# A change to a kernel

A Trainium2 kernel in raw Bass. Each change is traced through the code before it is run; then its result is given, and at the end why.

## The inputs

The reference program's inputs, by name, type and shape:

~~~text
x: float32 [6250, 256]
src: int32 [200000]
dst: int32 [200000]
edge_type_8: int32 [200000]
edge_weight: float32 [200000]
L0_gnn_weight: float32 [256, 256]
L0_ffn_Wr: float32 [256, 8]
L0_ffn_br: float32 [8]
L0_ffn_W1: float32 [8, 256, 512]
L0_ffn_b1: float32 [8, 512]
L0_ffn_W2: float32 [8, 512, 256]
L0_ffn_b2: float32 [8, 256]
L0_ffn_gamma: float32 [256]
L0_ffn_beta: float32 [256]
L1_gnn_W: float32 [8, 256, 256]
L1_gnn_W_root: float32 [256, 256]
L1_gnn_bias: float32 [256]
L1_ffn_gate_w: float32 [256, 8]
L1_ffn_gate_b: float32 [8]
L1_ffn_W1: float32 [8, 256, 512]
L1_ffn_b1: float32 [8, 512]
L1_ffn_W2: float32 [8, 512, 256]
L1_ffn_b2: float32 [8, 256]
~~~

## The kernel

This version passes the check below. Parts that the changes do not touch are left out, as marked.

~~~python
from contextlib import ExitStack
import concourse.bass as bass
from concourse import mybir
P = 128
N = 6250
D = 256
KD = D // P
NT = 50
NP = NT * P
NB = NT // 2
TOK = 2 * P
EDGES = 200000
GE = 4 * P
NG = 392
RINGS = (4, 8)
TURNS = NG // RINGS[1]
TYPE_RING = 2
R = 8
NE = 8
F = 512
KF = F // P
GW = D + R
EPS = 1e-5
PAD_NODE = N
CAPACITY = float(-(-N * 5 // (4 * NE)))
ALU = mybir.AluOpType
ACT = mybir.ActivationFunctionType
AX = mybir.AxisListType
# ... lines 29 to 31 left out
def gnn_ffn_two_layers(nc, x, src, dst, typ, wgt, dst_flat, typ_flat, W_gnn0, Wr, br, W1_0, b1_0, W2_0, b2_0,
                       gamma, beta, W_rel, W_root, bias1, gate_w, gate_b, W1_1, b1_1, W2_1, b2_1, out):
    table0 = nc.dram_tensor("table0", (NP, D), F32, kind="Internal").ap()
    table1 = nc.dram_tensor("table1", (NP * R, D), F32, kind="Internal").ap()
    x2_dram = nc.dram_tensor("x2_dram", (NP, D), F32, kind="Internal").ap()
    range_dram = nc.dram_tensor("range_dram", (NG, 2), I32, kind="Internal").ap()
    def tiles_of(t):
        return t.rearrange("(t p) d -> p t d", p=P)
    ctx = ExitStack()
    with ctx:
        def sem(name):
            return ctx.enter_context(nc.semaphore(name))
        def sb(name, shape, dt=F32, scope=ctx):
            return scope.enter_context(nc.sbuf_tensor(name, shape, dt))
        wx = sb("wx", [P, 2 * NE * KD * F])
        X = wx[:, 0:NT * D].rearrange("p (t d) -> p t d", t=NT)
# ... lines 48 to 51 left out
        W1e = wx[:, 0:NE * KD * F].rearrange("p (e k f) -> p e k f", e=NE, k=KD)
# ... lines 53 to 79 left out
        turns = sb("turns", [1, NB + 1], I32)
# ... lines 81 to 107 left out
        with ExitStack() as middle:
# ... lines 109 to 124 left out
            Y = sb("Y", [P, 4, 2 * D], F32, middle)
# ... lines 126 to 128 left out
        with ExitStack() as last:
# ... lines 130 to 132 left out
            TT = sb("TT", [3 * R, 2, 4, P], BF16, last)
            q = sb("q", [P, 2, D], F32, last)
            x2in = q
            qT = sb("qT", [P, KD, TOK], F32, last)
            qh = sb("qh", [P, 2, KF, TOK], F32, last)
# ... lines 138 to 140 left out
            b2e = sb("b2e", [NE, D], F32, last)
            logits = sb("logits", [P, 2, NE], F32, last)
            gs = sb("gs", [P, 6, 2, NE], F32, last)
            gcol = sb("gcol", [P, 2, 2], F32, last)
            cwS = sb("cwS", [P, 2, NE], F32, last)
            cwT = sb("cwT", [NE, 2, P], F32, last)
# ... lines 147 to 150 left out
        bank = [ctx.enter_context(nc.psum_tensor(f"bank{i}", [P, 512], F32)) for i in range(8)]
# ... lines 152 to 164 left out
        seg = [{n: sem(f"{n}{layer}") for n in "idx scaled S mm added Sx mmx W Wx TT".split()} for layer in range(2)]
        def group_range(eng, g):
            lo = eng.value_load(tile_range[0:1, bass.ds(g * 2, 1)], min_val=0, max_val=NT - 1)
            hi = eng.value_load(tile_range[0:1, bass.ds(g * 2 + 1, 1)], min_val=0, max_val=NT - 1)
            return lo, hi
        def pool_gather(pool, layer):
            G, table, ring, sg = (G0, G1)[layer], (table0, table1)[layer], RINGS[layer], seg[layer]
            with pool.Fori(0, NG // ring) as i:
                for k in range(ring):
                    pool.wait_ge(sg["added"], i * ring + (k + 1)).then_inc(s["pool_passed"], 1)
                    pool.wait_ge(sg["idx"], i * ring + (k + 1)).then_inc(s["pool_passed"], 1)
                    for j in range(4):
                        pool.indirect_dma_start(
                            G[:, k, j, 0:D], None, table[:, :],
                            bass.IndirectOffsetOnAxis(ap=idx_slot[:, k, j:j + 1], axis=0),
                        ).then_inc(gathered[layer][k], 16)
        def act_first_rows(layer):
            for k in range(RINGS[layer]):
                nc.scalar.copy(idx_slot[:, k, :], (src_i, idx1)[layer][:, 4 * k:4 * k + 4]).then_inc(seg[layer]["idx"], 1)
        def act_turn(act, layer, i):
            idx, ring, sg = (src_i, idx1)[layer], RINGS[layer], seg[layer]
            for k in range(ring):
                g = i * ring + k
                act.wait_ge(gathered[layer][k], i * 64 + 64)
                nc.scalar.copy(idx_slot[:, k, :], idx[:, bass.ds((g + ring) * 4, 4)]).then_inc(sg["idx"], 1)
                if layer == 0:
                    for j in range(4):
                        last = nc.scalar.activation(G0[:, k, j, 0:D], G0[:, k, j, 0:D], ACT.Copy,
                                                    scale=w_e[:, bass.ds(g * 4 + j, 1)])
                    last.then_inc(sg["scaled"], 1)
        def dve_turn(dve, layer, i):
            S, ring, sg = (S0, S1)[layer], RINGS[layer], seg[layer]
            width = (GW, D)[layer]
            def one_hot(g, t, slot, inverse_counts, ps):
                dve.drain()
                nc.vector.tensor_scalar(rel_node[:, :], dst_f[:, bass.ds(g * 4, 4)], tile_base[:, bass.ds(t, 1)],
                                        None, ALU.subtract)
                dve.drain()
                if layer == 0:
                    return nc.vector.tensor_tensor(
                        S[:, slot, :, :], iota[:, :].unsqueeze(1).to_broadcast([P, 4, P]),
                        rel_node[:, :].unsqueeze(2).to_broadcast([P, 4, P]), ALU.is_equal)
                inverse_counts()
                for j in range(4):
                    last = nc.vector.scalar_tensor_tensor(
                        out=S[:, slot, j, :], in0=iota[:, :], scalar=rel_node[:, j:j + 1],
                        in1=ps[:, j * P:(j + 1) * P], op0=ALU.is_equal, op1=ALU.mult)
                return last
            def types(k):
                if layer == 0:
                    return nc.vector.tensor_tensor(
                        G0[:, k, :, D:GW], iota8[:, :].unsqueeze(1).to_broadcast([P, 4, R]),
                        typ_f[:, bass.ds((i * ring + k) * 4, 4)].unsqueeze(2).to_broadcast([P, 4, R]), ALU.is_equal)
                dve.wait_ge(rows_in[k % TYPE_RING], i * (16 * (ring // TYPE_RING)) + 16 * (k // TYPE_RING + 1))
                return nc.vector.tensor_scalar(TT[:, k % 2, :, :].rearrange("p j e -> p (j e)"),
                                               typ_rows[:, k % TYPE_RING, :], lane8[0:3 * R, :], None,
                                               ALU.is_equal).then_inc(sg["TT"], 1)
            def add(ps, t):
                rows = acc[:, bass.ds(t, 1), 0:width].rearrange("p a d -> p (a d)")
                return nc.vector.tensor_tensor(rows, rows, ps[:, 0:width], ALU.add)
            los = []
            types(0)
            for k in range(ring + 1):
                if k < ring:
                    g = i * ring + k
                    lo, hi = group_range(dve, g)
                    los.append(lo)
                    if k + 1 < ring:
                        types(k + 1)
                    one_hot(g, lo, k % 2, lambda: dve.wait_ge(sg["W"], i * ring + (k + 1)),
                            bank[3 + k % 2]).then_inc(sg["S"], 1)
                    with dve.If(hi > lo):
                        with dve.Fori(lo + 1, hi + 1) as t:
                            dve.reg_add(extra_dve, extra_dve, 1)
                            n = dve.snap(extra_dve, min_val=1, max_val=NG * NT)
                            dve.wait_ge(sg["mm"], g + 1).then_inc(s["dve_passed"], 1)
                            one_hot(g, t, k % 2, lambda: dve.wait_ge(sg["Wx"], n), bank[5]).then_inc(sg["Sx"], 1)
                            dve.drain()
                            dve.wait_ge(sg["mmx"], n)
                            add(bank[2], t)
                            dve.drain()
                if k >= 1:
                    dve.drain()
                    dve.wait_ge(sg["mm"], i * ring + k)
                    add(bank[(k - 1) % 2], los[k - 1]).then_inc(sg["added"], 1)
        def pe_turn(pe, layer, i):
            G, S, ring, sg = (G0, G1)[layer], (S0, S1)[layer], RINGS[layer], seg[layer]
            width = (GW, D)[layer]
            def inverse_counts(ps, t, slot):
                for j in range(4):
                    last = pe.matmul(ps[:, j * P:(j + 1) * P], TT[:, slot, j, :],
                                     invT[:, bass.ds(t * P, P)], start=True, stop=True)
                return last
            def product(ps, slot, k):
                for j in range(4):
                    last = pe.matmul(ps[:, 0:width], S[:, slot, j, :], G[:, k, j, 0:width],
                                     start=(j == 0), stop=(j == 3))
                return last
            ranges = []
            for k in range(-1, ring):
                if k + 1 < ring:
                    ranges.append(group_range(pe, i * ring + (k + 1)))
                    if layer == 1:
                        pe.wait_ge(sg["TT"], i * ring + (k + 2 + TYPE_RING))
                        inverse_counts(bank[3 + (k + 1) % 2], ranges[-1][0], (k + 1) % 2).then_inc(sg["W"], 1)
                if k < 0:
                    continue
                g = i * ring + k
                lo, hi = ranges[k]
                if layer == 1:
                    pe.wait_ge(gathered[1][k], i * 64 + 64)
                else:
                    pe.wait_ge(sg["scaled"], g + 1)
                pe.wait_ge(sg["S"], g + 1)
                pe.wait_ge(sg["added"], g + (ring - 1))
                product(bank[k % 2], k % 2, k).then_inc(sg["mm"], 1)
                with pe.If(hi > lo):
                    with pe.Fori(lo + 1, hi + 1) as t:
                        pe.reg_add(extra_pe, extra_pe, 1)
                        n = pe.snap(extra_pe, min_val=1, max_val=NG * NT)
                        if layer == 1:
                            inverse_counts(bank[5], t, k % 2).then_inc(sg["Wx"], 1)
                        pe.wait_ge(sg["Sx"], n)
                        product(bank[2], k % 2, k).then_inc(sg["mmx"], 1)
        def turns_of_step(eng, b, turn):
            done = eng.value_load(turns[0:1, bass.ds(b, 1)], min_val=0, max_val=TURNS)
            need = eng.value_load(turns[0:1, bass.ds(b + 1, 1)], min_val=0, max_val=TURNS)
            with eng.If(need > done):
                with eng.Fori(done, need) as i:
                    turn(i)
        def steps(eng, first, both, final):
            first(0)
            with eng.Fori(1, NB) as b:
                both(b)
            final(NB)
        extra_dve = nc.vector.alloc_register("extra_dve")
        extra_pe = nc.tensor.alloc_register("extra_pe")
        block = ctx.enter_context(nc.Block())
        @block.gpsimd
        def _(pool):
            g = nc.gpsimd
            g.memset(ident[:, :], 0.0).then_inc(s["consts"], 1)
            g.memset(ones[:, :], 1.0).then_inc(s["consts"], 1)
            g.memset(minus_half[:, :], -0.5).then_inc(s["consts"], 1)
            for t, step, num, base, lanes in ((iota, 1, P, 0, 0), (iota8, 1, R, 0, 0), (iota_rev, -1, R, R, 0),
                                              (tile_base, P, NT, 0, 0), (lane_i, 0, 1, 0, 1),
                                              (turn1, 1, TURNS, 1, 0), (bound, 2, NB, 1, 0)):
                g.iota(t[:, :], pattern=[[step, num]], base=base, channel_multiplier=lanes,
                       allow_small_or_imprecise_dtypes=True).then_inc(s["consts"], 1)
            pool.wait_ge(s["consts"], 10)
            g.affine_select(out=ident[:, :], in_=ident[:, :], compare_op=ALU.not_equal, fill=1.0, base=0,
                            pattern=[[-1, P]], channel_multiplier=1).then_inc(s["consts"], 1)
            pool.wait_ge(s["table0_stats"], 1)
            g.tensor_tensor(rstd[:, :], var_eps[:, :], minus_half[:, :], ALU.pow).then_inc(s["table0_rstd"], 1)
            pool.wait_ge(s["table0_out"], 16)
            pool_gather(pool, 0)
            pool.wait_ge(s["x1_stats"], 1)
            g.tensor_tensor(rstd[:, :], var_eps[:, :], minus_half[:, :], ALU.pow).then_inc(s["x1_rstd"], 1)
            with pool.Fori(0, NB) as b:
                for n, var, out_sem in ((0, s["ln1_var"], s["ln1_rstd"]), (1, s["ln2_var"], s["ln2_rstd"])):
                    pool.wait_ge(var, b + 1)
                    g.tensor_tensor(ln_rs[:, n, :], ln_ve[:, n, :], minus_half[:, 0:2], ALU.pow).then_inc(out_sem, 1)
            for r in range(4):
                pool.wait_ge(y_out[r], 16 * (NT + 1))
            pool_gather(pool, 1)
        @block.sync
        def _(sp):
            for r in range(4):
                sp.sem_inc(y_out[r], 16)
            sp.sem_inc(s["o_out"], 16)
# ... lines 335 to 377 left out
            for e in range(NE):
                sp.dma_start(W1e[:, e, :, :], W1_1[e].rearrange("(k p) f -> p k f", p=P)).then_inc(s["experts_in"], 16)
                sp.dma_start(W2e[:, e, :, :], W2_1[e].rearrange("(k p) d -> p k d", p=P)).then_inc(s["experts_in"], 16)
            for r in range(4):
                sp.wait_ge(y_out[r], 16 * (NT + 1))
            sp.dma_start(gw[:, :, :], gate_w.rearrange("(k p) n -> p k n", p=P)).then_inc(s["last_in"], 16)
            sp.dma_start(gbb[:, :], gate_b.rearrange("(a n) -> a n", a=1).to_broadcast([P, NE])).then_inc(s["last_in"], 16)
            sp.dma_start(b1e[:, :, :], b1_1.rearrange("e p k -> p e k")).then_inc(s["last_in"], 16)
            sp.dma_start(b2e[:, :], b2_1).then_inc(s["last_in"], 16)
            def turn(i):
                for k in range(RINGS[1]):
                    g = i * RINGS[1] + k
                    sp.wait_ge(seg[1]["TT"], g + 1)
                    sp.dma_start(typ_rows[:, k % TYPE_RING, :], typ_flat.rearrange("(a g) -> a g", a=1)
                                 [:, bass.ds(g * GE, GE)].to_broadcast([3 * R, GE])).then_inc(rows_in[k % TYPE_RING], 16)
            def load_x2(b):
                sp.wait_ge(s["qT_ps"], b + 1)
                sp.dma_start(x2in[:, :, :], tiles_of(x2_dram)[:, bass.ds(b * 2, 2), :]).then_inc(s["x2_in"], 16)
            def store(b):
                sp.wait_ge(s["o_ready"], b + 1)
                sp.dma_start(tiles_of(out)[:, bass.ds(b * 2, 2), :], o[:, :, :]).then_inc(s["o_out"], 16)
            for b in range(2):
                turns_of_step(sp, b, turn)
                load_x2(b)
            with sp.Fori(2, NB) as b:
                turns_of_step(sp, b, turn)
                load_x2(b)
                store(b - 2)
            store(NB - 2)
            store(NB - 1)
            sp.wait_ge(s["o_out"], 16 * (NB + 1))
        @block.scalar
        def _(act):
            act.wait_ge(s["edges_in"], 64)
            act_first_rows(0)
            with act.Fori(0, NG // RINGS[0]) as i:
                act_turn(act, 0, i)
            act.wait_ge(seg[0]["added"], NG + RINGS[0])
            with act.Fori(0, NB) as b:
                act.wait_ge(s["aggT_ps"], b + 1)
                nc.scalar.copy(aggS[:, :, :], acc[:, bass.ds(b * 2, 2), 0:D]).then_inc(s["agg_copied"], 1)
            for c in range(7):
# ... lines 420 to 432 left out
            with act.Fori(0, NB) as b:
# ... lines 434 to 444 left out
                for t in range(2):
                    for r in range(4):
                        act.wait_ge(y_out[r], b * 32 + (16 * t + 16))
                        act.wait_ge(s["y_ps"], b * 8 + (4 * t + r + 1))
                        nc.scalar.copy(Y[:, r, :], bank[4 + r % 2][:, :]).then_inc(s["y_sb"], 1)
            act_first_rows(1)
            act.wait_ge(s["last_in"], 64)
            def hidden(b, e):
                for u in range(2):
                    act.wait_ge(s["u1_ps"], b * (2 * NE) + (2 * e + u + 1))
                    for v in range(2):
                        f = 2 * u + v
                        gelu = nc.scalar.activation(qh[:, e % 2, f, :], bank[1 + u][:, v * TOK:(v + 1) * TOK],
                                                    ACT.Gelu, bias=b1e[:, e, f:f + 1])
                    gelu.then_inc(s["u1_sb"], 1)
            def spread(b):
                act.wait_ge(s["x3_var"], b + 1)
                nc.scalar.activation(sd[:, :], sd[:, :], ACT.Sqrt).then_inc(s["x3_sd"], 1)
            def transposed(b):
                act.wait_ge(s["qT_ps"], b + 2)
                nc.scalar.copy(qT[:, :, :].rearrange("p k t -> p (k t)"), bank[0][:, :]).then_inc(s["qT_sb"], 1)
            def step(b, sums=True, experts=True):
                if sums:
                    turns_of_step(act, b, lambda i: act_turn(act, 1, i))
                if experts:
                    hidden(b - 1, 0)
                    hidden(b - 1, 1)
                    act.wait_ge(s["exp_in"], b)
                    nc.scalar.activation(gs[:, 1, :, :], gs[:, 0, :, :], ACT.Exp).then_inc(s["exp_out"], 1)
                if sums:
                    spread(b)
                if experts:
                    for e in range(2, NE):
                        hidden(b - 1, e)
                if sums:
                    transposed(b)
            steps(act, lambda b: step(b, experts=False), step, lambda b: step(b, sums=False))
        @block.tensor
        def _(pe):
            pe.sem_inc(s["aggT_ps"], 1)
            pe.sem_inc(s["qT_ps"], 1)
# ... lines 486 to 491 left out
            def transposes(ps, tiles, count):
                for t in range(2):
                    for k in range(KD):
                        last = pe.transpose(ps[:, (2 * k + t) * P:(2 * k + t + 1) * P], tiles[:, t, k * P:(k + 1) * P],
                                            ident[:, :])
                return last.then_inc(count, 1)
# ... lines 498 to 527 left out
            with pe.Fori(0, NB) as b:
# ... lines 529 to 551 left out
                for t in range(2):
# ... lines 553 to 559 left out
                    for k in range(KD):
                        mm = pe.matmul(bank[6 + t][:, 0:D], hnT[:, k, t * P:(t + 1) * P], Wrel[:, k, R * D:],
                                       start=(k == 0), stop=(k == KD - 1))
                    mm.then_inc(s["root_ps"], 1)
            pe.reg_mov(extra_pe, 0)
            pe.wait_ge(s["last_in"], 64)
            pe.wait_ge(s["experts_in"], 16 * 2 * NE)
            def hidden(b, e):
                for u in range(2):
                    pe.wait_ge(s["u1_sb"], b * (2 * NE) + (2 * e + u + 1))
                    for v in range(2):
                        f = 2 * u + v
                        for k in range(KD):
                            mm = pe.matmul(bank[1 + u][:, v * TOK:(v + 1) * TOK], W1e[:, e, k, f * P:(f + 1) * P],
                                           qT[:, k, :], start=(k == 0), stop=(k == KD - 1))
                    mm.then_inc(s["u1_ps"], 1)
            def output(b, e):
                pe.wait_ge(s["u1_sb"], b * (2 * NE) + (2 * e + 4))
                pe.wait_ge(s["u2_sb"], b * NE + (e + 1))
                for t in range(2):
                    for f in range(KF):
                        mm = pe.matmul(bank[3 + e % 2][:, t * D:(t + 1) * D], qh[:, e % 2, f, t * P:(t + 1) * P],
                                       W2e[:, e, f, :], start=(f == 0), stop=(f == KF - 1))
                mm.then_inc(s["u2_ps"], 1)
            def gated_biases(b):
                pe.wait_ge(s["cw_ready"], b + 1)
                for t in range(2):
                    tr = pe.transpose(bank[7][0:NE, t * P:(t + 1) * P], cwS[:, t, :], ident[:, :])
                tr.then_inc(s["cwT_ps"], 1)
                pe.wait_ge(s["cwT_sb"], b + 1)
                for t in range(2):
                    mm = pe.matmul(bank[6][:, t * D:(t + 1) * D], cwT[:, t, :], b2e[:, :], start=True, stop=True)
                mm.then_inc(s["bias_ps"], 1)
            def logit_products(b):
                pe.wait_ge(s["q_ready"], b + 1)
                transposes(bank[0], q, s["qT_ps"])
                pe.wait_ge(s["qT_sb"], b + 1)
                for t in range(2):
                    for k in range(KD):
                        mm = pe.matmul(bank[7][:, 2 * P + t * NE:2 * P + (t + 1) * NE], qT[:, k, t * P:(t + 1) * P],
                                       gw[:, k, :], start=(k == 0), stop=(k == KD - 1))
                mm.then_inc(s["lg_ps"], 1)
            def step(b, sums=True, experts=True):
                if sums:
                    turns_of_step(pe, b, lambda i: pe_turn(pe, 1, i))
                    summed = pe.value_load(turns[0:1, bass.ds(b + 1, 1)], min_val=0, max_val=TURNS) * RINGS[1]
                else:
                    summed = NG
                if experts:
                    pe.wait_ge(seg[1]["added"], summed + RINGS[1])
                    for e in range(NE + 1):
                        if e < NE:
                            hidden(b - 1, e)
                        if e == 1:
                            gated_biases(b - 1)
                        if e >= 1:
                            output(b - 1, e - 1)
                if sums:
                    logit_products(b)
            steps(pe, lambda b: step(b, experts=False), step, lambda b: step(b, sums=False))
        @block.vector
        def _(dve):
            v = nc.vector
            dve.drain().then_inc(s["y_sb"], 2)
            dve.drain().then_inc(s["root_sb"], 2)
            dve.drain().then_inc(s["u1_sb"], 2)
            dve.drain().then_inc(s["u2_sb"], 2)
            def row_stats(rows, b):
                for t in range(2):
                    v.bn_stats(stats[:, t, :], rows[:, bass.ds(b * 2 + t, 1), 0:D].rearrange("p a d -> p (a d)"))
                dve.drain()
                for t in range(2):
                    v.bn_aggr(mv2[:, t, :], stats[:, t, :])
                dve.drain()
                v.tensor_copy(mv[:, bass.ds(b * 2, 2), :], mv2[:, :, :])
# ... lines 635 to 715 left out
            def softmax(src_row, n):
                v.tensor_reduce(gc[:, 0:1], src_row, AX.X, ALU.max)
                dve.drain()
                v.tensor_scalar(gt[:, 0, :], src_row, gc[:, 0:1], None, ALU.subtract).then_inc(s["soft_in"], 1)
                dve.wait_ge(s["soft_exp"], n)
                v.tensor_reduce(gc[:, 1:2], gt[:, 1, :], AX.X, ALU.add)
                dve.drain()
                v.reciprocal(gc[:, 2:3], gc[:, 1:2])
                dve.drain()
                v.tensor_scalar(gt[:, 3, :], gt[:, 1, :], gc[:, 2:3], None, ALU.mult)
                dve.drain()
# ... lines 727 to 777 left out
            def per_tile(t):
                return t[:, :].unsqueeze(1).to_broadcast([P, 2, D])
# ... lines 780 to 820 left out
            dve.drain().then_inc(seg[1]["added"], RINGS[1])
            dve.drain().then_inc(seg[1]["TT"], TYPE_RING)
            dve.reg_mov(extra_dve, 0)
            dve.wait_ge(s["last_in"], 64)
            def over_experts(col):
                return col.unsqueeze(2).to_broadcast([P, 2, NE])
            rev = iota_rev[:, :].unsqueeze(1).to_broadcast([P, 2, NE])
            def make_gates(b):
                dve.drain()
                dve.wait_ge(s["lg_ps"], b + 1)
                v.tensor_tensor(logits[:, :, :], bank[7][:, 2 * P:2 * P + 2 * NE].rearrange("p (t e) -> p t e", t=2),
                                gbb[:, :].unsqueeze(1).to_broadcast([P, 2, NE]), ALU.add)
                dve.drain()
                v.tensor_reduce(gcol[:, 0, :], logits[:, :, :], AX.X, ALU.max)
                dve.drain()
                v.tensor_tensor(gs[:, 0, :, :], logits[:, :, :], over_experts(gcol[:, 0, :]), ALU.subtract
                                ).then_inc(s["exp_in"], 1)
                dve.wait_ge(s["exp_out"], b + 1)
                v.tensor_reduce(gcol[:, 0, :], gs[:, 1, :, :], AX.X, ALU.add)
                dve.drain()
                v.reciprocal(gcol[:, 1, :], gcol[:, 0, :])
                dve.drain()
                v.tensor_tensor(gs[:, 0, :, :], gs[:, 1, :, :], over_experts(gcol[:, 1, :]), ALU.mult)
                dve.drain()
                v.tensor_copy(gs[:, 1, :, :], gs[:, 0, :, :])
                for n in range(2):
                    dve.drain()
                    v.tensor_reduce(gcol[:, 0, :], gs[:, 1, :, :], AX.X, ALU.max)
                    dve.drain()
                    v.tensor_tensor(gs[:, 2, :, :], gs[:, 1, :, :], over_experts(gcol[:, 0, :]), ALU.is_equal)
                    dve.drain()
                    v.tensor_tensor(gs[:, 2, :, :], gs[:, 2, :, :], rev, ALU.mult)
                    dve.drain()
                    v.tensor_reduce(gcol[:, 1, :], gs[:, 2, :, :], AX.X, ALU.max)
                    dve.drain()
                    v.tensor_tensor(gs[:, 3 + n, :, :], gs[:, 2, :, :], over_experts(gcol[:, 1, :]), ALU.is_equal)
                    dve.drain()
                    v.scalar_tensor_tensor(out=gs[:, 1, :, :], in0=gs[:, 3 + n, :, :], scalar=-4.0, in1=gs[:, 1, :, :],
                                           op0=ALU.mult, op1=ALU.add)
                v.tensor_tensor(gs[:, 3, :, :], gs[:, 3, :, :], gs[:, 4, :, :], ALU.add)
                dve.drain()
                v.tensor_tensor(cwS[:, :, :], gs[:, 3, :, :], gs[:, 0, :, :], ALU.mult).then_inc(s["cw_ready"], 1)
            def norm(b):
                batch = bass.ds(b * 2, 2)
                dve.drain()
                dve.wait_ge(s["x2_in"], b * 16 + 16)
                v.scalar_tensor_tensor(out=acc[:, batch, 0:D], in0=acc[:, batch, 0:D], scalar=0.0, in1=x2in[:, :, :],
                                       op0=ALU.max, op1=ALU.add)
                dve.drain()
                for t in range(2):
                    v.bn_stats(stats[:, t, :], acc[:, bass.ds(b * 2 + t, 1), 0:D].rearrange("p a d -> p (a d)"))
                dve.drain()
                for t in range(2):
                    v.bn_aggr(mv3[:, t, :], stats[:, t, :])
                dve.drain()
                v.tensor_scalar(sd[:, :], mv3[:, :, 1], EPS, None, ALU.add).then_inc(s["x3_var"], 1)
                dve.wait_ge(s["x3_sd"], b + 1)
                v.reciprocal(rs3[:, :], sd[:, :])
                dve.drain()
                for t in range(2):
                    v.tensor_scalar(q[:, t, :], acc[:, bass.ds(b * 2 + t, 1), 0:D].rearrange("p a d -> p (a d)"),
                                    mv3[:, t, 0:1], rs3[:, t:t + 1], ALU.subtract, ALU.mult)
                dve.drain().then_inc(s["q_ready"], 1)
            def experts_sum(b):
                dve.wait_ge(s["cwT_ps"], b + 1)
                v.tensor_copy(cwT[:, :, :], bank[7][0:NE, 0:2 * P].rearrange("p (t c) -> p t c", t=2)
                              ).then_inc(s["cwT_sb"], 1)
                dve.drain()
                dve.wait_ge(s["bias_ps"], b + 1)
                dve.wait_ge(s["o_out"], b * 16 + 16)
                v.tensor_tensor(o[:, :, :], acc[:, bass.ds(b * 2, 2), 0:D],
                                bank[6][:, :].rearrange("p (t d) -> p t d", t=2), ALU.add)
                for e in range(NE):
                    dve.drain()
                    dve.wait_ge(s["u2_ps"], b * NE + (e + 1))
                    for t in range(2):
                        fma = v.scalar_tensor_tensor(out=o[:, t, :], in0=bank[3 + e % 2][:, t * D:(t + 1) * D],
                                                     scalar=cwS[:, t, e:e + 1], in1=o[:, t, :],
                                                     op0=ALU.mult, op1=ALU.add)
                    fma.then_inc(s["u2_sb"], 1)
                dve.drain().then_inc(s["o_ready"], 1)
            def step(b, sums=True, experts=True):
                if sums:
                    turns_of_step(dve, b, lambda i: dve_turn(dve, 1, i))
                if experts:
                    make_gates(b - 1)
                if sums:
                    norm(b)
                if experts:
                    experts_sum(b - 1)
            steps(dve, lambda b: step(b, experts=False), step, lambda b: step(b, sums=False))
def kernel(**inputs):
    import numpy as _np
    import concourse.bacc as _bacc
    from concourse import mybir as _mybir
    from concourse.bass_utils import run_bass_kernel_spmd as _run
    a = {k: _np.ascontiguousarray(v) for k, v in inputs.items()}
    pad = NG * GE - EDGES
    def padded(v, value, more=0):
        return _np.concatenate([v, _np.full(pad + more, value, v.dtype)])
    def by_partition(v):
        return _np.ascontiguousarray(v.reshape(-1, P).T)
    def hidden_bias(v):
        return _np.ascontiguousarray(v.reshape(NE, KF, P).transpose(0, 2, 1))
    dst_flat = padded(a["dst"], PAD_NODE)
    typ_flat = padded(a["edge_type_8"], 0)
    ins = {
        "x": _np.concatenate([a["x"], _np.zeros((NP - N, D), a["x"].dtype)]),
        "src": by_partition(padded(a["src"], 0, RINGS[0] * GE)),
        "dst": by_partition(dst_flat),
        "typ": by_partition(typ_flat),
        "wgt": by_partition(padded(a["edge_weight"], 0)),
        "dst_flat": dst_flat,
        "typ_flat": typ_flat,
        "W_gnn0": a["L0_gnn_weight"],
        "Wr": a["L0_ffn_Wr"],
        "br": a["L0_ffn_br"],
        "W1_0": a["L0_ffn_W1"],
        "b1_0": hidden_bias(a["L0_ffn_b1"]),
        "W2_0": a["L0_ffn_W2"],
        "b2_0": a["L0_ffn_b2"],
        "gamma": a["L0_ffn_gamma"],
        "beta": a["L0_ffn_beta"],
        "W_rel": a["L1_gnn_W"],
        "W_root": a["L1_gnn_W_root"],
        "bias1": a["L1_gnn_bias"],
        "gate_w": a["L1_ffn_gate_w"],
        "gate_b": a["L1_ffn_gate_b"],
        "W1_1": a["L1_ffn_W1"],
        "b1_1": hidden_bias(a["L1_ffn_b1"]),
        "W2_1": a["L1_ffn_W2"],
        "b2_1": a["L1_ffn_b2"],
    }
    nc = _bacc.Bacc("TRN2", target_bir_lowering=False, num_devices=1)
    arrays, args = {}, []
    for name, v in ins.items():
        arrays[f"in_{name}"] = v
        args.append(nc.dram_tensor(f"in_{name}", v.shape, _mybir.dt.from_np(v.dtype), kind="ExternalInput").ap())
    out = nc.dram_tensor("out_0_dram", (NP, D), _mybir.dt.float32, kind="ExternalOutput").ap()
    gnn_ffn_two_layers(nc, *args, out)
    r = _run(nc, [arrays], core_ids=[0])
    return r.results[0]["out_0_dram"][:N]
~~~

## The check

Each version is built for the chip and then run in the instruction-level simulator with its race detector on. The run must end, and the outputs must be finite and agree with the reference within bounds. A version can fail by a data race, a semaphore race, a deadlock, NaN or inf, wrong values, a read of memory that it has not written, or a refusal by the build. The simulator fills memory that was never written with NaN and refuses most reads of bytes that still belong to an earlier tile.

## Change 1, to the kernel above

~~~diff
--- before.py
+++ after.py
@@ -181,10 +181,11 @@
         def act_first_rows(layer):
             for k in range(RINGS[layer]):
                 nc.scalar.copy(idx_slot[:, k, :], (src_i, idx1)[layer][:, 4 * k:4 * k + 4]).then_inc(seg[layer]["idx"], 1)
-        def act_turn(act, layer, i):
+        def act_turn(act, layer, i, units={}):
             idx, ring, sg = (src_i, idx1)[layer], RINGS[layer], seg[layer]
             for k in range(ring):
                 g = i * ring + k
+                run(units, k)
                 act.wait_ge(gathered[layer][k], i * 64 + 64)
                 nc.scalar.copy(idx_slot[:, k, :], idx[:, bass.ds((g + ring) * 4, 4)]).then_inc(sg["idx"], 1)
                 if layer == 0:
@@ -192,7 +193,10 @@
                         last = nc.scalar.activation(G0[:, k, j, 0:D], G0[:, k, j, 0:D], ACT.Copy,
                                                     scale=w_e[:, bass.ds(g * 4 + j, 1)])
                     last.then_inc(sg["scaled"], 1)
-        def dve_turn(dve, layer, i):
+        def run(units, k):
+            for unit in units.get(k, ()):
+                unit()
+        def dve_turn(dve, layer, i, units={}):
             S, ring, sg = (S0, S1)[layer], RINGS[layer], seg[layer]
             width = (GW, D)[layer]
             def one_hot(g, t, slot, inverse_counts, ps):
@@ -232,22 +236,25 @@
                     if k + 1 < ring:
                         types(k + 1)
                     one_hot(g, lo, k % 2, lambda: dve.wait_ge(sg["W"], i * ring + (k + 1)),
-                            bank[3 + k % 2]).then_inc(sg["S"], 1)
+                            bank[2 + k % 2]).then_inc(sg["S"], 1)
+                if k >= 1:
+                    dve.drain()
+                    dve.wait_ge(sg["mm"], i * ring + k)
+                    add(bank[(k - 1) % 2], los[k - 1]).then_inc(sg["added"], 1)
+                if k < ring:
                     with dve.If(hi > lo):
                         with dve.Fori(lo + 1, hi + 1) as t:
                             dve.reg_add(extra_dve, extra_dve, 1)
                             n = dve.snap(extra_dve, min_val=1, max_val=NG * NT)
                             dve.wait_ge(sg["mm"], g + 1).then_inc(s["dve_passed"], 1)
-                            one_hot(g, t, k % 2, lambda: dve.wait_ge(sg["Wx"], n), bank[5]).then_inc(sg["Sx"], 1)
+                            one_hot(g, t, k % 2, lambda: dve.wait_ge(sg["Wx"], n), bank[2 + k % 2]
+                                    ).then_inc(sg["Sx"], 1)
                             dve.drain()
                             dve.wait_ge(sg["mmx"], n)
-                            add(bank[2], t)
+                            add(bank[(k + 1) % 2], t)
                             dve.drain()
-                if k >= 1:
-                    dve.drain()
-                    dve.wait_ge(sg["mm"], i * ring + k)
-                    add(bank[(k - 1) % 2], los[k - 1]).then_inc(sg["added"], 1)
-        def pe_turn(pe, layer, i):
+                run(units, k)
+        def pe_turn(pe, layer, i, units={}):
             G, S, ring, sg = (G0, G1)[layer], (S0, S1)[layer], RINGS[layer], seg[layer]
             width = (GW, D)[layer]
             def inverse_counts(ps, t, slot):
@@ -266,9 +273,10 @@
                     ranges.append(group_range(pe, i * ring + (k + 1)))
                     if layer == 1:
                         pe.wait_ge(sg["TT"], i * ring + (k + 2 + TYPE_RING))
-                        inverse_counts(bank[3 + (k + 1) % 2], ranges[-1][0], (k + 1) % 2).then_inc(sg["W"], 1)
+                        inverse_counts(bank[2 + (k + 1) % 2], ranges[-1][0], (k + 1) % 2).then_inc(sg["W"], 1)
                 if k < 0:
                     continue
+                run(units, k)
                 g = i * ring + k
                 lo, hi = ranges[k]
                 if layer == 1:
@@ -283,20 +291,33 @@
                         pe.reg_add(extra_pe, extra_pe, 1)
                         n = pe.snap(extra_pe, min_val=1, max_val=NG * NT)
                         if layer == 1:
-                            inverse_counts(bank[5], t, k % 2).then_inc(sg["Wx"], 1)
+                            inverse_counts(bank[2 + k % 2], t, k % 2).then_inc(sg["Wx"], 1)
                         pe.wait_ge(sg["Sx"], n)
-                        product(bank[2], k % 2, k).then_inc(sg["mmx"], 1)
-        def turns_of_step(eng, b, turn):
+                        product(bank[(k + 1) % 2], k % 2, k).then_inc(sg["mmx"], 1)
+        def turns_of_step(eng, b, turn, early=None, late=None):
             done = eng.value_load(turns[0:1, bass.ds(b, 1)], min_val=0, max_val=TURNS)
             need = eng.value_load(turns[0:1, bass.ds(b + 1, 1)], min_val=0, max_val=TURNS)
-            with eng.If(need > done):
-                with eng.Fori(done, need) as i:
-                    turn(i)
-        def steps(eng, first, both, final):
-            first(0)
+            if early is None:
+                with eng.If(need > done):
+                    with eng.Fori(done, need) as i:
+                        turn(i, {})
+                return
+            for n, units in enumerate((early, late)):
+                with eng.If(need > done + n):
+                    turn(eng.value_load(turns[0:1, bass.ds(b, 1)], min_val=0, max_val=TURNS - 1 - n) + n, units)
+                with eng.If(done + (n + 1) > need):
+                    alone(units)
+            with eng.If(need > done + 2):
+                with eng.Fori(done + 2, need) as i:
+                    turn(i, {})
+        def alone(units):
+            for k in units:
+                run(units, k)
+        def steps(eng, step):
+            step(0, experts=False)
             with eng.Fori(1, NB) as b:
-                both(b)
-            final(NB)
+                step(b)
+            step(NB, sums=False)
         extra_dve = nc.vector.alloc_register("extra_dve")
         extra_pe = nc.tensor.alloc_register("extra_pe")
         block = ctx.enter_context(nc.Block())
@@ -384,7 +405,7 @@
             sp.dma_start(gbb[:, :], gate_b.rearrange("(a n) -> a n", a=1).to_broadcast([P, NE])).then_inc(s["last_in"], 16)
             sp.dma_start(b1e[:, :, :], b1_1.rearrange("e p k -> p e k")).then_inc(s["last_in"], 16)
             sp.dma_start(b2e[:, :], b2_1).then_inc(s["last_in"], 16)
-            def turn(i):
+            def turn(i, units):
                 for k in range(RINGS[1]):
                     g = i * RINGS[1] + k
                     sp.wait_ge(seg[1]["TT"], g + 1)
@@ -393,18 +414,9 @@
             def load_x2(b):
                 sp.wait_ge(s["qT_ps"], b + 1)
                 sp.dma_start(x2in[:, :, :], tiles_of(x2_dram)[:, bass.ds(b * 2, 2), :]).then_inc(s["x2_in"], 16)
-            def store(b):
-                sp.wait_ge(s["o_ready"], b + 1)
-                sp.dma_start(tiles_of(out)[:, bass.ds(b * 2, 2), :], o[:, :, :]).then_inc(s["o_out"], 16)
-            for b in range(2):
+            with sp.Fori(0, NB) as b:
                 turns_of_step(sp, b, turn)
                 load_x2(b)
-            with sp.Fori(2, NB) as b:
-                turns_of_step(sp, b, turn)
-                load_x2(b)
-                store(b - 2)
-            store(NB - 2)
-            store(NB - 1)
             sp.wait_ge(s["o_out"], 16 * (NB + 1))
         @block.scalar
         def _(act):
@@ -454,7 +466,7 @@
                     act.wait_ge(s["u1_ps"], b * (2 * NE) + (2 * e + u + 1))
                     for v in range(2):
                         f = 2 * u + v
-                        gelu = nc.scalar.activation(qh[:, e % 2, f, :], bank[1 + u][:, v * TOK:(v + 1) * TOK],
+                        gelu = nc.scalar.activation(qh[:, e % 2, f, :], bank[4 + u][:, v * TOK:(v + 1) * TOK],
                                                     ACT.Gelu, bias=b1e[:, e, f:f + 1])
                     gelu.then_inc(s["u1_sb"], 1)
             def spread(b):
@@ -462,23 +474,32 @@
                 nc.scalar.activation(sd[:, :], sd[:, :], ACT.Sqrt).then_inc(s["x3_sd"], 1)
             def transposed(b):
                 act.wait_ge(s["qT_ps"], b + 2)
-                nc.scalar.copy(qT[:, :, :].rearrange("p k t -> p (k t)"), bank[0][:, :]).then_inc(s["qT_sb"], 1)
+                nc.scalar.copy(qT[:, :, :].rearrange("p k t -> p (k t)"), bank[7][:, :]).then_inc(s["qT_sb"], 1)
+            def exps(b):
+                act.wait_ge(s["exp_in"], b + 1)
+                nc.scalar.activation(gs[:, 1, :, :], gs[:, 0, :, :], ACT.Exp).then_inc(s["exp_out"], 1)
+            def store(b):
+                act.wait_ge(s["o_ready"], b + 1)
+                act.dma_start(tiles_of(out)[:, bass.ds(b * 2, 2), :], o[:, :, :]).then_inc(s["o_out"], 16)
             def step(b, sums=True, experts=True):
-                if sums:
-                    turns_of_step(act, b, lambda i: act_turn(act, 1, i))
+                early = {0: [lambda: exps(b - 1), lambda: hidden(b - 1, 0)], 1: [lambda: hidden(b - 1, 1)],
+                         3: [lambda: hidden(b - 1, 2)], 5: [lambda: hidden(b - 1, 3)], 7: [lambda: hidden(b - 1, 4)]}
+                late = {1: [lambda: hidden(b - 1, 5)], 4: [lambda: hidden(b - 1, 6)]}
+                if not experts:
+                    turns_of_step(act, b, lambda i, units: act_turn(act, 1, i))
+                elif sums:
+                    turns_of_step(act, b, lambda i, units: act_turn(act, 1, i, units), early, late)
+                else:
+                    alone(early)
+                    alone(late)
                 if experts:
-                    hidden(b - 1, 0)
-                    hidden(b - 1, 1)
-                    act.wait_ge(s["exp_in"], b)
-                    nc.scalar.activation(gs[:, 1, :, :], gs[:, 0, :, :], ACT.Exp).then_inc(s["exp_out"], 1)
+                    hidden(b - 1, NE - 1)
                 if sums:
                     spread(b)
+                    transposed(b)
                 if experts:
-                    for e in range(2, NE):
-                        hidden(b - 1, e)
-                if sums:
-                    transposed(b)
-            steps(act, lambda b: step(b, experts=False), step, lambda b: step(b, sums=False))
+                    store(b - 1)
+            steps(act, step)
         @block.tensor
         def _(pe):
             pe.sem_inc(s["aggT_ps"], 1)
@@ -570,7 +591,7 @@
                     for v in range(2):
                         f = 2 * u + v
                         for k in range(KD):
-                            mm = pe.matmul(bank[1 + u][:, v * TOK:(v + 1) * TOK], W1e[:, e, k, f * P:(f + 1) * P],
+                            mm = pe.matmul(bank[4 + u][:, v * TOK:(v + 1) * TOK], W1e[:, e, k, f * P:(f + 1) * P],
                                            qT[:, k, :], start=(k == 0), stop=(k == KD - 1))
                     mm.then_inc(s["u1_ps"], 1)
             def output(b, e):
@@ -578,52 +599,61 @@
                 pe.wait_ge(s["u2_sb"], b * NE + (e + 1))
                 for t in range(2):
                     for f in range(KF):
-                        mm = pe.matmul(bank[3 + e % 2][:, t * D:(t + 1) * D], qh[:, e % 2, f, t * P:(t + 1) * P],
+                        mm = pe.matmul(bank[6][:, t * D:(t + 1) * D], qh[:, e % 2, f, t * P:(t + 1) * P],
                                        W2e[:, e, f, :], start=(f == 0), stop=(f == KF - 1))
                 mm.then_inc(s["u2_ps"], 1)
-            def gated_biases(b):
+            def transpose_gates(b):
                 pe.wait_ge(s["cw_ready"], b + 1)
                 for t in range(2):
                     tr = pe.transpose(bank[7][0:NE, t * P:(t + 1) * P], cwS[:, t, :], ident[:, :])
                 tr.then_inc(s["cwT_ps"], 1)
+            def gated_biases(b):
                 pe.wait_ge(s["cwT_sb"], b + 1)
                 for t in range(2):
-                    mm = pe.matmul(bank[6][:, t * D:(t + 1) * D], cwT[:, t, :], b2e[:, :], start=True, stop=True)
+                    mm = pe.matmul(bank[7][:, t * D:(t + 1) * D], cwT[:, t, :], b2e[:, :], start=True, stop=True)
                 mm.then_inc(s["bias_ps"], 1)
+            def transpose_q(b):
+                pe.wait_ge(s["q_ready"], b + 1)
+                transposes(bank[7], q, s["qT_ps"])
             def logit_products(b):
-                pe.wait_ge(s["q_ready"], b + 1)
-                transposes(bank[0], q, s["qT_ps"])
                 pe.wait_ge(s["qT_sb"], b + 1)
                 for t in range(2):
                     for k in range(KD):
-                        mm = pe.matmul(bank[7][:, 2 * P + t * NE:2 * P + (t + 1) * NE], qT[:, k, t * P:(t + 1) * P],
+                        mm = pe.matmul(bank[7][:, t * NE:(t + 1) * NE], qT[:, k, t * P:(t + 1) * P],
                                        gw[:, k, :], start=(k == 0), stop=(k == KD - 1))
                 mm.then_inc(s["lg_ps"], 1)
             def step(b, sums=True, experts=True):
+                def h(e):
+                    return lambda: hidden(b - 1, e)
+                def y(e):
+                    return lambda: output(b - 1, e)
+                early = {0: [h(0)], 1: [lambda: transpose_gates(b - 1), h(1)], 2: [lambda: gated_biases(b - 1), y(0)],
+                         3: [h(2)], 4: [y(1)], 5: [h(3)], 6: [y(2)], 7: [h(4)]}
+                late = {0: [y(3)], 1: [h(5)], 3: [y(4)], 4: [h(6)], 6: [y(5)]}
+                if not experts:
+                    turns_of_step(pe, b, lambda i, units: pe_turn(pe, 1, i))
+                elif sums:
+                    turns_of_step(pe, b, lambda i, units: pe_turn(pe, 1, i, units), early, late)
+                else:
+                    alone(early)
+                    alone(late)
+                if experts:
+                    hidden(b - 1, NE - 1)
+                    output(b - 1, NE - 2)
                 if sums:
-                    turns_of_step(pe, b, lambda i: pe_turn(pe, 1, i))
-                    summed = pe.value_load(turns[0:1, bass.ds(b + 1, 1)], min_val=0, max_val=TURNS) * RINGS[1]
-                else:
-                    summed = NG
+                    transpose_q(b)
                 if experts:
-                    pe.wait_ge(seg[1]["added"], summed + RINGS[1])
-                    for e in range(NE + 1):
-                        if e < NE:
-                            hidden(b - 1, e)
-                        if e == 1:
-                            gated_biases(b - 1)
-                        if e >= 1:
-                            output(b - 1, e - 1)
+                    output(b - 1, NE - 1)
                 if sums:
                     logit_products(b)
-            steps(pe, lambda b: step(b, experts=False), step, lambda b: step(b, sums=False))
+            steps(pe, step)
         @block.vector
         def _(dve):
             v = nc.vector
             dve.drain().then_inc(s["y_sb"], 2)
             dve.drain().then_inc(s["root_sb"], 2)
             dve.drain().then_inc(s["u1_sb"], 2)
-            dve.drain().then_inc(s["u2_sb"], 2)
+            dve.drain().then_inc(s["u2_sb"], 1)
             def row_stats(rows, b):
                 for t in range(2):
                     v.bn_stats(stats[:, t, :], rows[:, bass.ds(b * 2 + t, 1), 0:D].rearrange("p a d -> p (a d)"))
@@ -828,7 +858,7 @@
             def make_gates(b):
                 dve.drain()
                 dve.wait_ge(s["lg_ps"], b + 1)
-                v.tensor_tensor(logits[:, :, :], bank[7][:, 2 * P:2 * P + 2 * NE].rearrange("p (t e) -> p t e", t=2),
+                v.tensor_tensor(logits[:, :, :], bank[7][:, 0:2 * NE].rearrange("p (t e) -> p t e", t=2),
                                 gbb[:, :].unsqueeze(1).to_broadcast([P, 2, NE]), ALU.add)
                 dve.drain()
                 v.tensor_reduce(gcol[:, 0, :], logits[:, :, :], AX.X, ALU.max)
@@ -881,34 +911,42 @@
                     v.tensor_scalar(q[:, t, :], acc[:, bass.ds(b * 2 + t, 1), 0:D].rearrange("p a d -> p (a d)"),
                                     mv3[:, t, 0:1], rs3[:, t:t + 1], ALU.subtract, ALU.mult)
                 dve.drain().then_inc(s["q_ready"], 1)
-            def experts_sum(b):
+            def gates_copied(b):
                 dve.wait_ge(s["cwT_ps"], b + 1)
                 v.tensor_copy(cwT[:, :, :], bank[7][0:NE, 0:2 * P].rearrange("p (t c) -> p t c", t=2)
                               ).then_inc(s["cwT_sb"], 1)
-                dve.drain()
+            def start_output(b):
                 dve.wait_ge(s["bias_ps"], b + 1)
                 dve.wait_ge(s["o_out"], b * 16 + 16)
                 v.tensor_tensor(o[:, :, :], acc[:, bass.ds(b * 2, 2), 0:D],
-                                bank[6][:, :].rearrange("p (t d) -> p t d", t=2), ALU.add)
-                for e in range(NE):
-                    dve.drain()
-                    dve.wait_ge(s["u2_ps"], b * NE + (e + 1))
-                    for t in range(2):
-                        fma = v.scalar_tensor_tensor(out=o[:, t, :], in0=bank[3 + e % 2][:, t * D:(t + 1) * D],
-                                                     scalar=cwS[:, t, e:e + 1], in1=o[:, t, :],
-                                                     op0=ALU.mult, op1=ALU.add)
-                    fma.then_inc(s["u2_sb"], 1)
-                dve.drain().then_inc(s["o_ready"], 1)
+                                bank[7][:, :].rearrange("p (t d) -> p t d", t=2), ALU.add)
+            def add_expert(b, e):
+                dve.drain()
+                dve.wait_ge(s["u2_ps"], b * NE + (e + 1))
+                for t in range(2):
+                    fma = v.scalar_tensor_tensor(out=o[:, t, :], in0=bank[6][:, t * D:(t + 1) * D],
+                                                 scalar=cwS[:, t, e:e + 1], in1=o[:, t, :], op0=ALU.mult, op1=ALU.add)
+                fma.then_inc(s["u2_sb"], 1)
             def step(b, sums=True, experts=True):
-                if sums:
-                    turns_of_step(dve, b, lambda i: dve_turn(dve, 1, i))
-                if experts:
-                    make_gates(b - 1)
+                def y(e):
+                    return lambda: add_expert(b - 1, e)
+                early = {0: [lambda: make_gates(b - 1)], 1: [lambda: gates_copied(b - 1)],
+                         3: [lambda: start_output(b - 1), y(0)], 5: [y(1)], 7: [y(2)]}
+                late = {1: [y(3)], 4: [y(4)], 7: [y(5)]}
+                if not experts:
+                    turns_of_step(dve, b, lambda i, units: dve_turn(dve, 1, i))
+                elif sums:
+                    turns_of_step(dve, b, lambda i, units: dve_turn(dve, 1, i, units), early, late)
+                else:
+                    alone(early)
+                    alone(late)
                 if sums:
                     norm(b)
                 if experts:
-                    experts_sum(b - 1)
-            steps(dve, lambda b: step(b, experts=False), step, lambda b: step(b, sums=False))
+                    add_expert(b - 1, NE - 2)
+                    add_expert(b - 1, NE - 1)
+                    dve.drain().then_inc(s["o_ready"], 1)
+            steps(dve, step)
 def kernel(**inputs):
     import numpy as _np
     import concourse.bacc as _bacc
~~~

### Trace

1. The diff, in order.
- `act_turn`, `dve_turn` and `pe_turn` gain `units`; `run(units, k)` calls closures at trip k.
- `dve_turn`: inverse counts move from banks 3/4 (extras in 5) to 2/3. The extra product moves from bank 2 to `bank[(k + 1) % 2]`. `add` of k-1 now precedes the extras of k. This serves both layers.
- `pe_turn`: the same banks, with units run between the inverse counts of k+1 and product k.
- `turns_of_step`: two peeled turns with units, `alone` when a turn is missing, then the rest.
- SP: one loop, no stores. ACT: `store` on `o_out`, gelu reads banks 4/5, qT reads bank 7, units.
- PE: hidden in banks 4/5, outputs in bank 6, gates, biases, q transposes and logits all in bank 7; the `added` wait goes.
- DVE: `u2_sb` starts at 1; `experts_sum` is split.

2. Does the extra product overwrite a bank still unread? For group g the extra goes where g-1's product was. DVE runs one_hot(g), then `add(bank[(k - 1) % 2], ...)`, then the extra's one_hot with its leading drain and the `Sx` increment. PE does `pe.wait_ge(sg["Sx"], n)` before the product, so the add of g-1 is complete. At k=0, bank 1 held the last group of the previous turn, added at trip `k == ring`. Product g+1 uses the same bank and waits `S` ≥ g+2, which DVE raises only after `add(bank[(k + 1) % 2], t)` and a drain. With two extras, the second `Sx` also follows the first add. No overlap remains, for layer 0 as well.

3. Do the inverse counts in banks 2/3 collide? At PE trip k, group k+1 writes bank 2+(k+1)%2, last read by one_hot and the extras of k-1. PE already waited `S` for k-1 and the last `Sx` of k-1 in the previous trip. Extras of k write bank 2+k%2 after PE waited `S` ≥ g+1, so the first read is over; a later extra follows the previous `Sx` wait. Across turns, k=-1 writes bank 2, last used by k=6. The accesses are ordered.

4. Is a G row freed too early, since `added` now rises before the extras? The count raised in trip k is for k-1, whose extras ended in trip k-1 after `mmx`. Pool's overwrite therefore follows every reader. TT slot (k+1)%2 is rewritten at trip k after the extras of k-1 waited `mmx`; the S slot rewritten at k+2 follows `mm` of k in the add.

5. Bank 7, traced for c=b-1.
- `transpose_q(c)` writes it; ACT waits `qT_ps` ≥ c+2 (initial 1) and copies.
- Logits wait `qT_sb` ≥ c+1. `make_gates(c)` waits `lg_ps`.
- `transpose_gates` waits `cw_ready`, after the logits read. `gates_copied` waits `cwT_ps`.
- `gated_biases` waits `cwT_sb`; `start_output` waits `bias_ps`.
- `transpose_q(b)` waits `q_ready` ≥ b+1, raised by a drain after `start_output(c)` on DVE.
Every handover has its wait, and the column range 0:16 for logits matches on both sides.

6. Bank 6 and the counters. `output(c, e)` waits `u2_sb` ≥ 8c+e+1; starting at 1, that means all 8c+e earlier adds are complete, right for a single bank. `hidden` waits 16c+2e+u+1 with initial 2, so the gelu two earlier in bank 4+u is done. `output` waits 16c+2e+4, both gelus of e. The t=0 group ends before the t=1 group begins in bank 6, so the Trainium skill's PSUM page, which says a start matmul clears written bits but not data, leaves t=0 intact.

7. Is `qh[e % 2]` overwritten before its output product? PE order is h0, h1, y0, h2, y1, h3, y2, h4, y3, h5, y4, h6, y5, h7, y6, transpose_q, y7. Each h(e) follows y(e-2), and ACT's gelu waits `u1_ps` of h(e). The Trainium skill's TensorE page states that matmuls complete in program order, so y(e-2) has read its slot. h0 and h1 of the next step follow y6 and y7. qT is overwritten by `transposed(b)` after `qT_ps`, raised after h7.

8. Is there a cycle among PE, DVE and ACT?
- Trip 0: PE h0 needs only old gelus; product 0 needs one_hot(0). DVE runs extras 0, then `make_gates`; ACT first waits `exp_in`. Gathers of this turn use indices copied in the previous turn, so ACT's stall does not hold product 0.
- Trip 1: PE inverse count 2 needs types(2), after DVE's gates; `transpose_gates` then precedes product 1, and DVE's extras 1 precede `gates_copied`.
- Trip 2: biases and y0. Trip 3: PE h2 needs ACT h1; DVE `start_output` and y0 follow PE trip 2.
- Trips 4 to 7: y1 needs add 0 (DVE 3), y2 at 6 needs add 1 (DVE 5), h4 needs gelu h3 (ACT 5).
- Late: y3 at 0 needs add 2 (DVE early 7), y4 at 3 needs add 3 (DVE 1), h6 at 4 needs h5 (ACT 1), y5 at 6 needs add 4 (DVE 4).
- Tail: ACT h7 needs PE h7, then `spread` serves norm; PE y6 is issued before `transpose_q` blocks, y7 after it needs add 6, which DVE makes after norm. No wait points backwards.
With no turn, `alone` runs the same order.

9. Does `turns_of_step` lose or repeat a turn or unit? need-done=0: both `alone`. 1: turn(done, early), then done+2 > need gives `alone(late)`. 2: both turns. 5: both, then done+2 to need. The load bounds hold: need ≤ 49 and need > done+n give done ≤ 48-n. All engines read the same values.

10. DVE hazards and `o`. `add_expert` drains before reading `o` and `cwS`; `make_gates` drains before rewriting `cwS`, after add 7 of the previous step. `start_output` reads acc of batch c, drained inside norm(c); the turns of step b add to later tiles by the meaning of `turns`, whose construction is left out and unchanged. `store(c)` waits `o_ready` ≥ c+1, raised by a drain. `start_output` waits `o_out` ≥ 16c+16, so one store is in flight at a time. SP's first 16 precede any ACT store, through DVE's wait. Steps 1 to 25 store 25 times; SP waits 16*26. A DMA issued from ACT is legal by the Trainium skill's DMA page.

11. Handover from the middle phase: the new first uses of banks 2, 4 to 7. PE waits `last_in`, which SP raises after all `y_out`, hence after ACT's last Y copy; its bank-2 write also waits `TT` ≥ 3, which follows DVE's middle. Bank 7 waits `q_ready`; hidden and outputs come in step 1. Nothing from the middle is still reading. `load_x2(0)` passes on the initial `qT_ps` of 1.

12. No fault survives. The riskiest new access is the extra product in the neighbour's bank, closed by the `Sx` wait after the moved `add`; next is the six-fold use of bank 7, closed by `q_ready`. Register pressure from peeled turns cannot be settled from the lines. The forecast is a pass.

Verdict before the run: it passes the check (chance of passing: 83 in 100).

### Result

The version passed the check.

## Why change 1 passed

A near version deadlocked:

~~~text
DeadlockException: Deadlock detected!
simulate(): machine quiescent with 8 timeline(s) still parked — deadlock:
  Core 0: DVE waits for PE, PE waits for DVE.
  The program has branches, so an instruction said to be still to come may never run.
  Core 0: DVE is stuck at I-7505 (TensorCopy, kernel.py:916): cwT_ps (Sem167) is 0 and must be >= 1. PE I-3180 (Matmult, kernel.py:608) would add 1, but comes 6 instructions after I-10384, where PE is stuck; 2 more instructions would add to it.
[cut]
~~~

From that version to this one:

~~~diff
--- before.py
+++ after.py
@@ -628,5 +628,5 @@
                 def y(e):
                     return lambda: output(b - 1, e)
-                early = {0: [h(0)], 1: [h(1)], 2: [lambda: transpose_gates(b - 1), y(0), lambda: gated_biases(b - 1)],
+                early = {0: [h(0)], 1: [lambda: transpose_gates(b - 1), h(1)], 2: [lambda: gated_biases(b - 1), y(0)],
                          3: [h(2)], 4: [y(1)], 5: [h(3)], 6: [y(2)], 7: [h(4)]}
                 late = {0: [y(3)], 1: [h(5)], 3: [y(4)], 4: [h(6)], 6: [y(5)]}
~~~

It holds because the gate transpose sits early enough on PE. DVE runs `gates_copied` at the end of its trip 1, waiting for `cwT_ps`. By then it has issued types(0), types(1) and types(2), so `TT` stands at 8i + 5 (initial `TYPE_RING` = 2). PE reaches its units of trip k, for k up to 6, only after `pe.wait_ge(sg["TT"], i * ring + (k + 2 + TYPE_RING))`: 8i + 5 at k = 1, 8i + 6 at k = 2. With `1: [lambda: transpose_gates(b - 1), h(1)]` the wait is for types(2), which DVE issues before `gates_copied`.

The near version puts `transpose_gates` in PE's trip 2. Its wait of 8i + 6 needs types(3), which DVE issues only in its trip 2, behind `gates_copied`. The two versions also differ in the order of `y(0)` and `gated_biases` in that trip; both come after the stuck wait, so this plays no part. The message fits: DVE stands at the `TensorCopy` with `cwT_ps` 0, needing 1, and the PE `Matmult` that would add 1 comes 6 instructions after I-10384. I-10384 is not described; by the code PE stands at that `TT` wait, because the `cw_ready` wait behind it was met when `make_gates` ended, and the waits before it need nothing that DVE still has to do. The rule is the code's: each engine runs its stream in order, so a unit inherits every wait before it.

On a chip. No chip run of this version is shown, and a pass in the simulator leaves that open.

The trace in hindsight. The forecast was right. Step 8 decided it: it pairs "PE inverse count 2 needs types(2)" with `transpose_gates` at trip 1, and the near version breaks that pairing, though the `TT` values were not set beside DVE's place in its stream. Step 12 is false in "the six-fold use of bank 7": PE writes it four times per step (q transposes, logits, gate transposes, biases) and it is read four times (`transposed`, `make_gates`, `gates_copied`, `start_output`). The other counts recompute. Steps 10 and 11 rest partly on left-out lines: how `turns` is built, and the middle phase's readers of the banks. The pass settles those, and the register doubt of step 12, for this build and simulated run only.

To carry over. When work units are interleaved into another loop's trips on several engines, write for each unit the semaphore value its engine must already have waited for at that trip, and check that the partner engine raises it before the unit in which it waits for this one.
